# A change to a kernel

A Trainium2 kernel in raw Bass. Each change is traced through the code before it is run; then its result is given, and at the end why.

## The inputs

From the reference program:

~~~python
kernel_name = 'mk_adaln_attn_ffn_d1_seqx_r8_3a2bba'
~~~

The reference program's inputs, by name, type and shape:

~~~text
x: float32 [4, 256, 256]
fside_BxSxS_0: float32 [4, 256, 256]
cond_512: float32 [4, 64]
L0_cond_w: float32 [256]
L0_cond_u: float32 [256]
L0_attn_key: float32 [2, 256, 256]
L0_attn_value: float32 [2, 256, 256]
L0_attn_Wqkv: float32 [768, 256]
L0_attn_bqkv: float32 [768]
L0_attn_Wproj: float32 [256, 256]
L0_attn_bproj: float32 [256]
L0_cond2_w: float32 [256]
L0_cond2_u: float32 [256]
L0_ffn_gate_w: float32 [64, 256]
L0_ffn_gate_bias: float32 [64]
L0_ffn_w1: float32 [64, 64, 256]
L0_ffn_w2: float32 [64, 256, 64]
L0_ffn_shared_up: float32 [256, 256]
L0_ffn_shared_down: float32 [256, 256]
~~~

## The kernel

This version passes the check below. Parts that the changes do not touch are left out, as marked.

~~~python
from contextlib import ExitStack
import concourse.bass as bass
from concourse import mybir
P = 128
B, S, C = 4, 256, 256
TOK = B * S
KC = C // P
H, HD = 16, 16
HB = H // KC
QT = S // P
E, I = 64, 64
G, GT, TOPK = 8, 4, 6
EG = E // G
# ... lines 14 to 19 stand in the diff
MAXROW = 96
# ... lines 21 to 26 stand in the diff
F32 = mybir.dt.float32
F32R = mybir.dt.float32r
I32 = mybir.dt.int32
ALU = mybir.AluOpType
ACT = mybir.ActivationFunctionType
AX_X = mybir.AxisListType.X
V_W1, V_U1, V_W2, V_U2, V_BQ, V_BK, V_BP = (KC * n for n in range(7))
# ... lines 34 to 39 stand in the diff
        def sem(name):
            return ctx.enter_context(nc.semaphore(name))
        ps = ctx.enter_context(nc.psum_tensor("ps", [P, 8, 512], F32))
        x_sb = sb("x_sb", [P, KC, TOK])
        f_sb = sb("f_sb", [P, KC, TOK])
        vec = sb("vec", [P, NVEC])
        cond_sb = sb("cond_sb", [P, B, TD])
        wi = sb("wi", [P, KC, 3 * C])
        wo = sb("wo", [P, KC, C])
        gw = sb("gw", [P, KC, E])
# ... lines 50 to 59 stand in the diff
        tf = sb("tf", [P, B])
        thalf = sb("thalf", [P, B])
# ... lines 62 to 65 left out
        clip = sb("clip", [P, 4, KC, S])
        gkv = clip[:, 0:2]
        ex = sb("ex", [P, 4, KC, S])
# ... lines 69 to 74 left out
        den2 = sb("den2", [P, 3, KC, S])
        hid1 = sb("hid1", [P, KC, S])
        qk_hi = sb("qk_hi", [P, 2, KC, S], F32R)
        qk_lo = sb("qk_lo", [P, 2, KC, S], F32R)
        v_aug = sb("v_aug", [P, 2, QT, H, 32])
        fill = sb("fill", [P, S])
        q_st = sb("q_st", [P, SLOTS, HB, S], F32R)
        k_st = sb("k_st", [P, SLOTS, HB, S], F32R)
# ... lines 83 to 91 left out
        ex2 = sb("ex2", [P, KC, S])
        hid2 = sb("hid2", [P, KC, S])
        hid_hi = sb("hid_hi", [P, KC, TOK], F32R)
        hid_lo = sb("hid_lo", [P, KC, TOK], F32R)
# ... lines 96 to 113 left out
        masked = sb("masked", [P, QT, E + 2])
        etop = sb("etop", [P, QT, 8])
        erep = sb("erep", [P, QT, E + 2])
        wsel = sb("wsel", [P, QT, E])
        wsum = sb("wsum", [P, QT])
# ... lines 119 to 132 stand in the diff
        ld_vec, ld_w, ld_gate = sem("ld_vec"), sem("ld_w"), sem("ld_gate")
        fill_ready, ld_fill = sem("fill_ready"), sem("ld_fill")
# ... lines 135 to 143 stand in the diff
        ln1_ready, lnsum1_ready, rec1_ready, hid1_ready = sem("ln1_ready"), sem("lnsum1_ready"), sem("rec1_ready"), sem("hid1_ready")
        misc_full = [sem(f"misc_full{i}") for i in range(2)]
        misc_free = [sem(f"misc_free{i}") for i in range(2)]
        qk_hi_ready, qk_lo_ready, v_ready = sem("qk_hi_ready"), sem("qk_lo_ready"), sem("v_ready")
        s_ready, max_ready, nmax_hi_ready, nmax_lo_ready = sem("s_ready"), sem("max_ready"), sem("nmax_hi_ready"), sem("nmax_lo_ready")
        t_ready, prob_ready, pv_ready, o_raw_ready = sem("t_ready"), sem("prob_ready"), sem("pv_ready"), sem("o_raw_ready")
# ... lines 150 to 158 stand in the diff
            return (KC * b + half) % SLOTS
        def turn(b, half):
            return (KC * b + half) // SLOTS + 1
        def bank_s(n):
            return ps[:, n % 2, :].rearrange("p (t k) -> p t k", t=QT)
        def bank_t(n):
            return ps[:, 2 + n % 2, :].rearrange("p (t q) -> p t q", t=QT)
# ... lines 166 to 168 left out
        for b in range(B):
            nxt, last = b + 1 < B, b > 0
# ... lines 171 to 182 left out
        def job_bank(job):
            return ps[:, 6 + job_no[job] % 2, :]
# ... lines 185 to 190 left out
        def job_wait(eng, job):
            n = job_no[job]
# ... lines 193 to 202 stand in the diff
            return slice(b * S, (b + 1) * S)
        block = ctx.enter_context(nc.Block())
        @block.sync
        def _(sp):
            sp.dma_start(vec[:], vecs).then_inc(ld_vec, 16)
            sp.dma_start(cond_sb[:], cond.partition_broadcast(P)).then_inc(ld_vec, 16)
            for b in range(B):
                sp.dma_start(f_sb[:, :, tok(b)], fT[:, :, tok(b)]).then_inc(ld_f[b], 16)
                sp.dma_start(x_sb[:, :, tok(b)], xT[:, :, tok(b)]).then_inc(ld_x[b], 16)
                if b == 0:
                    sp.dma_start(wi[:], w_in).then_inc(ld_w, 16)
                    sp.dma_start(bvb[:], bv.partition_broadcast(P)).then_inc(ld_w, 16)
                    sp.dma_start(wo[:], w_out).then_inc(ld_w, 16)
                    sp.wait_ge(fill_ready, 2)
                    for st, r0, r1 in ((q_st, STACK, MAXROW), (k_st, STACK, MAXROW), (k_st, MAXROW, MAXROW + 2)):
                        sp.dma_start(st[r0:r1].rearrange("p n h s -> p (n h) s").bitcast(F32),
# ... lines 219 to 224 stand in the diff
                        sp.wait_ge(ready, 4 * b + 2 * w + 2)
                        sp.dma_start(qk_dram[w, b, :, n].rearrange("t d (h s) -> (d h) t s", s=S),
                                     part[:, w].bitcast(F32)).then_inc(st_qk[w], 16)
            def load_stack(w, b, half):
                n = slot(b, half)
                sp.wait_ge(st_qk[w], 32 * (b + 1))
                if turn(b, half) > 1:
                    sp.wait_ge(t_ready, HB * (KC * b + half - SLOTS + 1))
# ... lines 233 to 240 left out
            def load_rows(b, half):
                for n, (src, ready) in enumerate(((nmax_hi, nmax_hi_ready), (nmax_lo, nmax_lo_ready))):
                    sp.wait_ge(ready, KC * b + half + 1)
                    dst = q_st[MAXROW + n:MAXROW + n + 1, slot(b, half)]
                    sp.dma_start(dst.rearrange("p h (t q) -> p (h t) q", t=QT).bitcast(F32),
                                 src[:, half, :].bitcast(F32)).then_inc(ld_rows[slot(b, half)], 16)
# ... lines 247 to 250 left out
            for b in range(B):
# ... lines 252 to 255 left out
                        load_stack(w, b + 1, 0)
# ... lines 257 to 273 stand in the diff
                    sp.dma_start(out[:, oc, half * HT:(half + 1) * HT], res[:, oc, half, :]).then_inc(st_out, 16)
            sp.wait_ge(st_out, 16 * 2 * KC)
        @block.gpsimd
        def _(pool):
            g = nc.gpsimd
            g.memset(ident[:], 0.0).then_inc(pool_const, 1)
# ... lines 280 to 290 stand in the diff
                pool.wait_ge(ex_ready, 4 * b + 3)
                if b > 0:
                    pool.wait_ge(bwd_ready, 8 * b)
                g.tensor_tensor(ekv[:], ex[:, 0], f, ALU.mult).then_inc(pool_pre, 1)
                for n in range(2):
                    g.tensor_tensor(gk[:, n], gk[:, n], ex[:, 0], ALU.subtract).then_inc(pool_pre, 1)
                for n in range(2):
                    pool.wait_ge(pool_pre, 5 * b + 2 + n)
                    g.tensor_tensor(gkv[:, n], gk[:, n], f, ALU.mult).then_inc(pool_pre, 1)
# ... lines 300 to 325 left out
            for b in range(B):
# ... lines 327 to 333 left out
                if b > 0:
# ... lines 335 to 359 stand in the diff
            a.preload_act_table_set("natural_log_exp_and_others")
# ... lines 361 to 412 left out
            def evacuate_o_ch(b):
                job_wait(sc, ("oc", b))
                if b > 0:
                    n = job_no[("proj", b - 1)]
                    sc.wait_ge(misc_full[n % 2], n // 2 + 1)
                a.activation(o_ch[:], job_bank(("oc", b)).rearrange("p (t q) -> p t q", t=KC), ACT.Copy).then_inc(o_ch_ready, 1)
                sc.wait_ge(o_ch_ready, b + 1)
                sc.sem_inc(job_free(("oc", b)), 1)
            def second_exp(b):
                sc.wait_ge(clip2_ready, b + 1)
                a.activation(ex2[:], ex2[:], ACT.Exp, scale=-1.0).then_inc(ex2_ready, 1)
                sc.wait_ge(den_ready, 2 * b + 2)
                a.activation(den2[:, b % 3], den2[:, b % 3], ACT.Ln).then_inc(lne2_ready, 1)
                sc.wait_ge(ex2_ready, b + 1)
                a.activation(ex2[:], ex2[:], ACT.Ln, bias=1.0).then_inc(lne2_ready, 1)
            def second_rec(b):
                sc.wait_ge(lnsum2_ready, b + 1)
                a.activation(den2[:, b % 3], den2[:, b % 3], ACT.Exp, scale=-1.0).then_inc(rec2_ready, 1)
            def round_hidden(b):
                sc.wait_ge(hid2_ready, b + 1)
                a.activation(hid_hi[:, :, tok(b)], hid2[:], ACT.Copy).then_inc(hid_hi_ready, 1)
# ... lines 434 to 464 stand in the diff
            exponentials(1)
# ... lines 466 to 470 left out
            for b in range(B):
# ... lines 472 to 484 left out
                if b > 0:
                    evacuate_o_ch(b - 1)
# ... lines 487 to 494 stand in the diff
                if b > 0:
                    second_rec(b - 1)
# ... lines 497 to 500 left out
                if b > 0:
# ... lines 502 to 513 stand in the diff
                if b > 1:
                    evacuate_w(b - 2)
                if b + 3 < B:
                    exponentials(b + 3)
# ... lines 518 to 566 stand in the diff
            TT = v.tensor_tensor
            v.memset(fill[0:MAXROW], 0.0).then_inc(fill_ready, 1)
            v.memset(fill[MAXROW:P], 1.0).then_inc(fill_ready, 1)
# ... lines 570 to 577 stand in the diff
                    dve.wait_ge(ex_ready, 4 * b)
                    dve.wait_ge(esum_ready, 4 * b)
                f = f_sb[:, :, tok(b)]
                v.tensor_scalar(clip[:, 0], f, 30.0, None, ALU.min).then_inc(clip_ready, 1)
                for n, u in enumerate((V_U1, V_U2)):
                    for c in range(KC):
                        v.tensor_scalar(clip[:, 1 + n, c], f[:, c], vec[:, u + c:u + c + 1], 30.0,
                                        ALU.add, ALU.min).then_inc(clip_ready, 1)
                dve.wait_ge(ld_x[b], 16)
                v.tensor_scalar(clip[:, 3], x_sb[:, :, tok(b)], -41.0, None, ALU.max).then_inc(clip_ready, 1)
# ... lines 588 to 682 left out
            def normalise(b):
                for qt in range(QT):
                    job = ("ot", b, qt)
                    job_wait(dve, job)
                    src = job_bank(job).rearrange("p (h c) -> p h c", c=32)
                    if b > 0 and qt == 0:
                        n = job_no[("oc", b - 1)]
                        dve.wait_ge(misc_full[n % 2], n // 2 + 1)
                    v.reciprocal(rsum[:, qt], src[:, :, HD]).then_inc(rsum_ready, 1)
                    dve.wait_ge(rsum_ready, QT * b + qt + 1)
                    TT(o_tok[:, qt], src[:, :, 0:HD], rsum[:, qt].unsqueeze(2).broadcast_to([P, H, HD]),
                       ALU.mult).then_inc(o_tok_ready, 1)
                    dve.wait_ge(o_tok_ready, QT * b + qt + 1)
                    dve.sem_inc(job_free(job), 1)
            def residual(b):
                job = ("proj", b)
                job_wait(dve, job)
                for c in range(KC):
                    v.scalar_tensor_tensor(x1[:, c, tok(b)], job_bank(job)[:, c * S:(c + 1) * S],
                                           vec[:, V_BP + c:V_BP + c + 1], x_sb[:, c, tok(b)], ALU.add,
                                           ALU.add).then_inc(x1_ready, 1)
                dve.wait_ge(x1_ready, KC * (b + 1))
                dve.sem_inc(job_free(job), 1)
                if b > 0:
                    dve.wait_ge(lnsum2_ready, b)
                v.tensor_scalar(ex2[:], x1[:, :, tok(b)], -41.0, None, ALU.max).then_inc(clip2_ready, 1)
            def hidden2(b):
                dve.wait_ge(rec2_ready, b + 1)
                dve.wait_ge(numden_ready, 4 * b + 4)
                if b > 0:
                    dve.wait_ge(hid_hi_ready, b)
                    dve.wait_ge(hid_lo_ready, b)
                    n = job_no[("gate", b - 1)]
                    dve.wait_ge(misc_full[n % 2], n // 2 + 1)
                v.scalar_tensor_tensor(hid2[:], num2[:, b % 3], cfac[:, b:b + 1], den2[:, b % 3], ALU.mult,
                                       ALU.mult).then_inc(hid2_ready, 1)
            def router(b):
                count = [b * ROUTE_STEPS]
                def step(ins):
                    ins.then_inc(route, 1)
                    count[0] += 1
                def settled():
                    dve.wait_ge(route, count[0])
# ... lines 726 to 790 left out
                settled()
                step(v.tensor_reduce(wsum[:], wsel[:], AX_X, ALU.add))
                yield
                settled()
                step(v.tensor_scalar(wsum1[:], wsum[:], 1e-20, None, ALU.add))
                yield
                settled()
# ... lines 798 to 822 stand in the diff
            first_sums(1)
# ... lines 824 to 840 left out
            route_last = iter(())
            for b in range(B):
# ... lines 843 to 875 left out
                next(route_last, None)
                if b > 0:
                    residual(b - 1)
                if nxt2:
                    scans(b + 2, 0, 6, 8)
                if nxt:
# ... lines 882 to 890 stand in the diff
                    scans(b + 2, 1, 0, 6)
                if b > 0:
                    hidden2(b - 1)
# ... lines 894 to 896 left out
                    num_den(b + 2, 0)
# ... lines 898 to 966 stand in the diff
            def project(b, name):
# ... lines 968 to 970 left out
                w = "qkv".index(name) * C
                for t in range(KC):
                    for c in range(KC):
# ... lines 974 to 976 left out
                        last = mm(job_bank(job)[:, t * S:(t + 1) * S], weights, tokens, start=(c == 0),
                                  stop=(c == KC - 1))
                last.then_inc(job_sem(job), 1)
            def scores(b, h):
# ... lines 981 to 985 left out
                for qt in range(QT):
                    last = mm(bank_s(n)[:, qt], q_st[0:MAXROW, slot(b, h // HB), h % HB, qt * P:(qt + 1) * P],
# ... lines 988 to 1026 left out
            def turn_normalised(b):
# ... lines 1028 to 1030 left out
                for c in range(KC):
                    for qt in range(QT):
                        last = nc.tensor.transpose(job_bank(job)[:, c * S + qt * P:c * S + (qt + 1) * P],
                                                   o_tok[:, qt, c * HB:(c + 1) * HB].rearrange("p h d -> p (h d)"), ident[:])
                last.then_inc(job_sem(job), 1)
            def project_out(b):
                job = ("proj", b)
                job_begin(pe, job)
                pe.wait_ge(o_ch_ready, b + 1)
                for t in range(KC):
                    for c in range(KC):
                        last = mm(job_bank(job)[:, t * S:(t + 1) * S], wo[:, c, t * P:(t + 1) * P], o_ch[:, c, :],
                                  start=(c == 0), stop=(c == KC - 1))
                last.then_inc(job_sem(job), 1)
            def gate(b):
                job = ("gate", b)
                job_begin(pe, job)
                pe.wait_ge(ld_gate, 32)
                pe.wait_ge(hid2_ready, b + 1)
                for t in range(QT):
                    for c in range(KC):
                        last = mm(job_bank(job)[:, t * E:(t + 1) * E], hid2[:, c, t * P:(t + 1) * P], gw[:, c, :],
                                  start=(c == 0), stop=(c == KC - 1))
                last.then_inc(job_sem(job), 1)
# ... lines 1055 to 1063 stand in the diff
                project(0, name)
            pe.wait_ge(ident_ready, 1)
            pe.wait_ge(dve_const, 1)
            pe.wait_ge(ld_fill, 48)
            def second_half(b):
# ... lines 1069 to 1078 left out
                    values(b - 1, 2)
                scores(b, HB + 2)
# ... lines 1081 to 1114 stand in the diff
                second_half(b)
                if b + 1 < B:
# ... lines 1117 to 1141 left out
                if b + 1 < B:
# ... lines 1143 to 1153 stand in the diff
                    gate(b - 1)
                values(b, 1)
                if b > 1:
                    turn_weights(b - 2)
            for h in range(HB + 2, H):
# ... lines 1159 to 1215 stand in the diff
    from concourse.bass_utils import run_bass_kernel_spmd
# ... lines 1217 to 1221 left out
    wqkv = arr("L0_attn_Wqkv").reshape(KC, HB, 3, HD, C)
# ... lines 1223 to 1225 left out
    cols = [arr("L0_cond_w"), arr("L0_cond_u"), arr("L0_cond2_w"), arr("L0_cond2_u"), bqkv[0], bqkv[1],
            arr("L0_attn_bproj")]
    up = np.concatenate([arr("L0_ffn_shared_up"), arr("L0_ffn_w1").reshape(E * I, C)])
    down = np.concatenate([arr("L0_ffn_shared_down").T, arr("L0_ffn_w2").transpose(0, 2, 1).reshape(E * I, C)])
    up = up.reshape(NT, P, KC, P).transpose(0, 3, 2, 1).reshape(NT, P, C)
# ... lines 1231 to 1240 left out
        "tiles": np.concatenate([up, down.reshape(NT, P, C)], axis=2),
# ... lines 1242 to 1250 left out
~~~

## The check

Each version is built for the chip and then run in the instruction-level simulator with its race detector on. The run must end, and the outputs must be finite and agree with the reference within bounds. A version can fail by a data race, a semaphore race, a deadlock, NaN or inf, wrong values, a read of memory that it has not written, or a refusal by the build. The simulator fills memory that was never written with NaN and refuses most reads of bytes that still belong to an earlier tile. The race detector takes semaphore waits and drains, with what follows from them, as order. Queue order serves between TensorE's matmuls and transposes, except in the row-tile case below; on another engine it does not order a compute instruction's write after an earlier compute instruction's read, whatever the distance. It also counts as data races, when nothing orders them, two engines on one PSUM bank and 32-partition quadrant, reads included; two matmuls from different row tiles of one tiling mode into one bank and quadrant; and two Pool instructions in which different Q7 cores both read or both write the same 16 partitions, the cores being counted from each operand's start partition. A wait on an engine's compute instruction covers its earlier compute instructions. Most reads of SBUF or PSUM bytes last written under another tensor's name are refused, padding included.

## Change 1, to the kernel above

~~~diff
--- before.py
+++ after.py
@@ -14,6 +14,8 @@
 TILES = E * I // P
 SHARED = 256 // P
 NT = TILES + SHARED
+UNITS = 2 * NT
+HEAD = 18
 TD = 64
 ROLE = 4
 STACK = ROLE * HD
@@ -21,6 +23,7 @@
 HT = 512
 SCALE = float(HD) ** 0.5
 SLOTS = 3
+RING = 4
 PRING = 8
 BIG = 1.0e30
 NONE = -3.0e38
@@ -34,6 +37,7 @@
 NVEC = 7 * KC
 def bass_adaln_attn_ffn(nc, xT, fT, cond, vecs, w_in, w_out, gate_w, bv, gate_bias, tiles, out):
     qk_dram = nc.dram_tensor("qk_split", (2, B, KC, 2, HD, HB * S), F32, kind="Internal").ap()
+    gates = nc.dram_tensor("gates", (NT, 2, TOK), F32, kind="Internal").ap()
     with ExitStack() as ctx:
         def sb(name, shape, dt=F32):
             return ctx.enter_context(nc.sbuf_tensor(name, shape, dt))
@@ -50,10 +54,7 @@
         bvb = sb("bvb", [P, C])
         gbb = sb("gbb", [P, E])
         ident = sb("ident", [P, P])
-        selval = sb("selval", [P, P])
-        sel_i = sb("sel_i", [P, P], I32)
-        tile_i = sb("tile_i", [P, TILES], I32)
-        tile_no = sb("tile_no", [P, TILES])
+        unity = sb("unity", [2 * SHARED, TOK])
         tsum = sb("tsum", [P, B])
         tex = sb("tex", [P, B])
         tden = sb("tden", [P, B])
@@ -119,14 +120,13 @@
         wsum1 = sb("wsum1", [P, QT])
         wrec = sb("wrec", [P, QT])
         wful = sb("wful", [P, QT, E])
-        wsplit = sb("wsplit", [P, QT, 2 * E])
-        w_ch = sb("w_ch", [P, TOK], F32R)
-        raw = clip[:, 0:2].rearrange("p k c s -> p k (c s)")
-        t_hi = k_st[:, 2, 0:4].rearrange("p (k n) s -> p k (n s)", k=2)
-        t_lo = k_st[:, 2, 4:8].rearrange("p (k n) s -> p k (n s)", k=2)
-        sel = k_st[:, 0, 0].rearrange("p (k m) -> p k m", k=2)
+        w_ch = sb("w_ch", [E, TOK])
+        raw = clip[:].rearrange("p k c s -> p k (c s)")
+        spread = ex[:].rearrange("p k c s -> p k (c s)")
+        t_hi = k_st[:, 2].rearrange("p (k n) s -> p k (n s)", k=RING)
+        t_lo = q_st[:, 2].rearrange("p (k n) s -> p k (n s)", k=RING)
         relu, sq, act = (scan[:, 2 * n:2 * n + 2].rearrange("p k c s -> p k (c s)") for n in range(3))
-        act_hi, act_lo = (q_st[:, 2, 4 * n:4 * n + 4].rearrange("p (k n) s -> p k (n s)", k=2) for n in range(2))
+        act_hi, act_lo = (x[:].rearrange("p k c s -> p k (c s)") for x in (qk_hi, qk_lo))
         res = f_sb[:].rearrange("p c (k s) -> p c k s", k=2)
         ld_f = [sem(f"ld_f{b}") for b in range(B)]
         ld_x = [sem(f"ld_x{b}") for b in range(B)]
@@ -135,9 +135,11 @@
         st_qk = [sem(f"st_qk{w}") for w in range(2)]
         ld_stack = [sem(f"ld_stack{n}") for n in range(SLOTS)]
         ld_rows = [sem(f"ld_rows{n}") for n in range(SLOTS)]
-        ld_raw = [sem(f"ld_raw{i}") for i in range(2)]
+        ld_raw = [sem(f"ld_raw{i}") for i in range(RING)]
+        ld_spread = [sem(f"ld_spread{i}") for i in range(RING)]
+        unity_ready, st_unity, st_gates = sem("unity_ready"), sem("st_unity"), sem("st_gates")
         st_out = sem("st_out")
-        pool_const, dve_const, ident_ready, tile_no_ready = sem("pool_const"), sem("dve_const"), sem("ident_ready"), sem("tile_no_ready")
+        pool_const, dve_const, ident_ready = sem("pool_const"), sem("dve_const"), sem("ident_ready")
         tsum_ready, setup_exp, setup_step, decay_ready = sem("tsum_ready"), sem("setup_exp"), sem("setup_step"), sem("decay_ready")
         clip_ready, ex_ready, pool_pre, esum_ready = sem("clip_ready"), sem("ex_ready"), sem("pool_pre"), sem("esum_ready")
         fwd_ready, bwd_ready, numden_ready, den_ready = sem("fwd_ready"), sem("bwd_ready"), sem("numden_ready"), sem("den_ready")
@@ -150,9 +152,8 @@
         rsum_ready, o_tok_ready, o_ch_ready, x1_ready = sem("rsum_ready"), sem("o_tok_ready"), sem("o_ch_ready"), sem("x1_ready")
         clip2_ready, ex2_ready, lne2_ready, lnsum2_ready, rec2_ready = sem("clip2_ready"), sem("ex2_ready"), sem("lne2_ready"), sem("lnsum2_ready"), sem("rec2_ready")
         hid2_ready, hid_hi_ready, hid_lo_ready = sem("hid2_ready"), sem("hid_hi_ready"), sem("hid_lo_ready")
-        gex_ready, route, wsplit_ready, w_ch_ready = sem("gex_ready"), sem("route"), sem("wsplit_ready"), sem("w_ch_ready")
-        up_hi_ready, up_lo_ready, dn_hi_ready, dn_lo_ready = sem("up_hi_ready"), sem("up_lo_ready"), sem("dn_hi_ready"), sem("dn_lo_ready")
-        sel_ready, h_ready, wb_ready, relu_ready = sem("sel_ready"), sem("h_ready"), sem("wb_ready"), sem("relu_ready")
+        gex_ready, route, wful_ready, w_ch_ready = sem("gex_ready"), sem("route"), sem("wful_ready"), sem("w_ch_ready")
+        t_hi_ready, t_lo_ready, h_ready, relu_ready = sem("t_hi_ready"), sem("t_lo_ready"), sem("h_ready"), sem("relu_ready")
         sq_ready, act_ready, act_hi_ready, act_lo_ready = sem("sq_ready"), sem("act_ready"), sem("act_hi_ready"), sem("act_lo_ready")
         down_done, res_ready = sem("down_done"), sem("res_ready")
         def slot(b, half):
@@ -193,10 +194,8 @@
             eng.wait_ge(misc_full[n % 2], n // 2 + 1)
         def job_free(job):
             return misc_free[job_no[job] % 2]
-        def bank_h(half):
-            return ps[:, half, :]
-        def bank_w(half):
-            return ps[:, 6 + half, :]
+        def bank_h(k):
+            return ps[:, k, :]
         def bank_acc(oc, half):
             return ps[:, 2 + 2 * oc + half, :]
         def tok(b):
@@ -219,6 +218,23 @@
                                      fill[r0:r1].unsqueeze(1).broadcast_to([r1 - r0, SLOTS * HB, S])).then_inc(ld_fill, 16)
             sp.dma_start(gw[:], gate_w).then_inc(ld_gate, 16)
             sp.dma_start(gbb[:], gate_bias.partition_broadcast(P)).then_inc(ld_gate, 16)
+            sp.wait_ge(unity_ready, 1)
+            sp.dma_start(gates[0:SHARED].rearrange("t r s -> (t r) s"), unity[:]).then_inc(st_unity, 16)
+            def load_raw(t, k):
+                sp.dma_start(raw[:, k], tiles[t]).then_inc(ld_raw[k], 16)
+            def load_spread(half, t, k):
+                for r in range(2):
+                    sp.dma_start(spread[r * (P // 2):(r + 1) * (P // 2), k],
+                                 gates[t, r, half * HT:(half + 1) * HT].unsqueeze(0).broadcast_to([P // 2, HT])
+                                 ).then_inc(ld_spread[k], 16)
+            def store_gates(b):
+                sp.wait_ge(w_ch_ready, b + 1)
+                sp.dma_start(gates[SHARED:NT, :, tok(b)].rearrange("t r s -> (t r) s"), w_ch[:, tok(b)]).then_inc(st_gates, 16)
+            def load_unit(n, half, t, k):
+                sp.wait_ge(t_lo_ready, n - RING + 1)
+                load_raw(t, k)
+                sp.wait_ge(act_ready, n - RING + 1)
+                load_spread(half, t, k)
             def store_qk(b):
                 for w in range(2):
                     for n, (part, ready) in enumerate(((qk_hi, qk_hi_ready), (qk_lo, qk_lo_ready))):
@@ -257,17 +273,35 @@
                 if b + 1 == B:
                     sp.wait_ge(ex_ready, 4 * B)
                     sp.wait_ge(esum_ready, 4 * B)
-                    for i in range(2):
-                        sp.dma_start(raw[:, i, :], tiles[i]).then_inc(ld_raw[i], 16)
+                    for n in range(RING):
+                        load_raw(n, n)
                 load_rows(b, 1)
                 if b + 1 < B:
                     for w in range(2):
                         load_stack(w, b + 1, 1)
-            with sp.Fori(0, NT // 2 - 1) as i:
-                for k in range(2):
-                    sp.wait_ge(dn_hi_ready, 2 * i + k + 1)
-                    sp.wait_ge(dn_lo_ready, 2 * i + k + 1)
-                    sp.dma_start(raw[:, k, :], tiles[2 * i + k + 2]).then_inc(ld_raw[k], 16)
+            sp.wait_ge(st_unity, 16)
+            sp.wait_ge(lnsum1_ready, B)
+            sp.wait_ge(bwd_ready, 8 * B)
+            store_gates(0)
+            store_gates(1)
+            sp.wait_ge(st_gates, 32)
+            for n in range(RING):
+                load_spread(0, n, n)
+            for n in range(RING, HEAD + RING):
+                load_unit(n, 0, n, n % RING)
+                if n == 8:
+                    store_gates(2)
+            store_gates(3)
+            with sp.Fori(0, (NT - HEAD - RING) // RING) as i:
+                for k in range(RING):
+                    n = RING * i + HEAD + RING + k
+                    load_unit(n, 0, n, (HEAD + k) % RING)
+            sp.wait_ge(st_gates, 64)
+            with sp.Fori(0, NT // RING) as i:
+                for k in range(RING):
+                    load_unit(RING * i + NT + k, 1, RING * i + k, (NT + k) % RING)
+            for n in range(UNITS - NT % RING, UNITS):
+                load_unit(n, 1, n - NT, n % RING)
             for half in range(2):
                 for oc in range(KC):
                     sp.wait_ge(res_ready, 2 * half + oc + 1)
@@ -280,11 +314,7 @@
             pool.wait_ge(pool_const, 1)
             g.affine_select(out=ident[:], in_=ident[:], compare_op=ALU.not_equal, fill=1.0, base=0,
                             pattern=[[-1, P]], channel_multiplier=1).then_inc(ident_ready, 1)
-            g.iota(sel_i[:], pattern=[[-1, 2], [0, E]], base=0, channel_multiplier=1).then_inc(pool_const, 1)
-            g.iota(tile_i[:], pattern=[[2, TILES]], base=0, channel_multiplier=0).then_inc(pool_const, 1)
-            pool.wait_ge(pool_const, 3)
-            g.tensor_copy(selval[:], sel_i[:]).then_inc(pool_const, 1)
-            g.tensor_copy(tile_no[:], tile_i[:]).then_inc(tile_no_ready, 1)
+            g.memset(unity[:], 1.0).then_inc(unity_ready, 1)
             def products(b):
                 f = f_sb[:, :, tok(b)]
                 pool.wait_ge(ld_f[b], 16)
@@ -335,25 +365,15 @@
                     split_hidden(b - 1)
                 if b + 2 < B:
                     add_logs1(b + 2)
-            def square(n, half):
+            def square(n, k):
                 pool.wait_ge(relu_ready, n + 1)
-                g.tensor_tensor(sq[:, half], relu[:, half], relu[:, half], ALU.mult).then_inc(sq_ready, 1)
-            for n in range(2 * SHARED):
-                k = n % SHARED
-                if n >= SHARED:
-                    pool.wait_ge(act_hi_ready, n - 1)
-                    pool.wait_ge(act_lo_ready, n - 1)
-                square(n, k)
-                pool.wait_ge(act_hi_ready, n + 1)
-                g.tensor_tensor(act_lo[:, k], sq[:, k], act_hi[:, k].bitcast(F32), ALU.subtract).then_inc(act_lo_ready, 1)
-            for half in range(2):
-                pool.wait_ge(act_lo_ready, 2 * (SHARED - 1) + half + 1)
-                pool.wait_ge(act_hi_ready, 2 * (SHARED - 1) + half + 1)
-                square(2 * SHARED + half, half)
-            with pool.Fori(1, TILES) as t:
-                for half in range(2):
-                    pool.wait_ge(act_ready, 2 * (t - 1) + half + 1)
-                    square(2 * (t + SHARED) + half, half)
+                g.tensor_tensor(sq[:, k], relu[:, k], relu[:, k], ALU.mult).then_inc(sq_ready, 1)
+            square(0, 0)
+            square(1, 1)
+            with pool.Fori(1, NT) as i:
+                for k in range(2):
+                    pool.wait_ge(act_ready, 2 * i + k - 1)
+                    square(2 * i + k, k)
         @block.scalar
         def _(sc):
             a = nc.scalar
@@ -434,31 +454,30 @@
             def gate_exp(b):
                 job = ("gate", b)
                 job_wait(sc, job)
-                if b > 0:
-                    sc.wait_ge(wsplit_ready, 2 * b)
                 a.activation(gex[:], job_bank(job)[:, 0:QT * E].rearrange("p (t e) -> p t e", t=QT), ACT.Exp,
                              scale=-1.0).then_inc(gex_ready, 1)
                 sc.wait_ge(gex_ready, b + 1)
                 sc.sem_inc(job_free(job), 1)
             def evacuate_w(b):
                 job_wait(sc, ("wt", b))
-                a.activation(w_ch[:, tok(b)], job_bank(("wt", b))[:, 0:S], ACT.Copy).then_inc(w_ch_ready, 1)
+                a.activation(w_ch[:, tok(b)], job_bank(("wt", b))[0:E, 0:S], ACT.Copy).then_inc(w_ch_ready, 1)
                 sc.wait_ge(w_ch_ready, b + 1)
                 sc.sem_inc(job_free(("wt", b)), 1)
-            def split_up(k):
-                sc.wait_ge(ld_raw[k], 16)
-                a.activation(t_hi[:, k, 0:C], raw[:, k, 0:C], ACT.Copy).then_inc(up_hi_ready, 1)
-            def split_down(k):
-                a.activation(t_hi[:, k, C:2 * C], raw[:, k, C:2 * C], ACT.Copy).then_inc(dn_hi_ready, 1)
-            def rectify(n, half):
+            def split_hi(n, k, turns):
+                sc.wait_ge(ld_raw[k], 16 * turns)
+                if not isinstance(n, int) or n >= RING:
+                    sc.wait_ge(down_done, n - RING + 1)
+                a.activation(t_hi[:, k], raw[:, k], ACT.Copy).then_inc(t_hi_ready, 1)
+            def rectify(n, k):
                 sc.wait_ge(h_ready, n + 1)
-                a.activation(relu[:, half], bank_h(half), ACT.Relu).then_inc(relu_ready, 1)
-            def round_act(n, half):
-                sc.wait_ge(act_ready, n - 2 * SHARED + 1)
-                a.activation(act_hi[:, half], act[:, half], ACT.Copy).then_inc(act_hi_ready, 1)
-            def round_shared(n, half):
-                sc.wait_ge(sq_ready, n + 1)
-                a.activation(act_hi[:, half], sq[:, half], ACT.Copy).then_inc(act_hi_ready, 1)
+                if not isinstance(n, int) or n >= 2:
+                    sc.wait_ge(sq_ready, n - 1)
+                a.activation(relu[:, k], bank_h(k), ACT.Relu).then_inc(relu_ready, 1)
+            def round_act(n, k):
+                sc.wait_ge(act_ready, n + 1)
+                if not isinstance(n, int) or n >= 2:
+                    sc.wait_ge(down_done, n - 1)
+                a.activation(act_hi[:, k], act[:, k], ACT.Copy).then_inc(act_hi_ready, 1)
             exponentials(0)
             log_den(0)
             reciprocal1(0)
@@ -487,8 +506,8 @@
                 probabilities(b, 2, 6)
                 negate_max(b, 1)
                 if b + 1 == B:
-                    split_up(0)
-                    split_up(1)
+                    split_hi(0, 0, 1)
+                    split_hi(1, 1, 1)
                 if b > 0:
                     second_exp(b - 1)
                 probabilities(b, 6, 7)
@@ -502,12 +521,8 @@
                     round_hidden(b - 1)
                 if b + 1 == B:
                     probabilities(b, HB, HB + 2)
-                if b + 1 == B:
-                    rectify(0, 0)
                 if b > 0:
                     gate_exp(b - 1)
-                if b + 1 == B:
-                    rectify(1, 1)
                 if b + 2 < B:
                     reciprocal1(b + 2)
                 evacuate_o(b, 1)
@@ -518,49 +533,36 @@
             probabilities(B - 1, HB + 2, HB + 4)
             probabilities(B - 1, HB + 4, H)
             evacuate_o(B - 1, 2)
-            split_down(0)
             evacuate_o(B - 1, 3)
-            round_shared(0, 0)
-            split_down(1)
-            round_shared(1, 1)
-            evacuate_o_ch(B - 1)
-            evacuate_w(B - 2)
-            second_exp(B - 1)
-            second_rec(B - 1)
-            round_hidden(B - 1)
-            gate_exp(B - 1)
-            for k in range(2):
-                sc.wait_ge(sq_ready, k + 1)
-                rectify(2 + k, k)
-                sc.wait_ge(ld_raw[k], 32)
-                a.activation(t_hi[:, k, 0:C], raw[:, k, 0:C], ACT.Copy).then_inc(up_hi_ready, 1)
-            for k in range(2):
-                sc.wait_ge(down_done, k + 1)
-                round_shared(2 + k, k)
-            evacuate_w(B - 1)
-            def tile(t, k, split=True, up_wait=None):
-                if split:
-                    sc.wait_ge(ld_raw[1 - k], up_wait)
-                    sc.wait_ge(h_ready, 2 * t)
-                    a.activation(t_hi[:, 1 - k, 0:C], raw[:, 1 - k, 0:C], ACT.Copy).then_inc(up_hi_ready, 1)
-                if isinstance(t, int) and t == SHARED:
-                    sc.wait_ge(down_done, 2 * SHARED - 1)
-                else:
-                    sc.wait_ge(down_done, 2 * (t - 1))
-                split_down(k)
-                for half in range(2):
-                    sc.wait_ge(sq_ready, 2 * (t - 1) + half + 1)
-                    rectify(2 * t + half, half)
-                for half in range(2):
-                    sc.wait_ge(down_done, 2 * (t - 1) + half + 1)
-                    round_act(2 * t + half, half)
-            tile(2, 0, split=False)
-            tile(3, 1, up_wait=48)
-            with sc.Fori(2, NT // 2 - 1) as i:
-                tile(2 * i, 0, up_wait=16 * i + 16)
-                tile(2 * i + 1, 1, up_wait=16 * i + 32)
-            tile(NT - 2, 0, up_wait=16 * (NT // 2))
-            tile(NT - 1, 1, split=False)
+            for n in range(HEAD):
+                rectify(n, n % 2)
+                if n == 1:
+                    evacuate_o_ch(B - 1)
+                if n == 3:
+                    second_exp(B - 1)
+                if n == 4:
+                    second_rec(B - 1)
+                if n == 5:
+                    round_hidden(B - 1)
+                if n == 6:
+                    gate_exp(B - 1)
+                if n > 0:
+                    round_act(n - 1, (n - 1) % 2)
+                split_hi(n + 2, (n + 2) % RING, (n + 2) // RING + 1)
+                if n == 3:
+                    evacuate_w(B - 2)
+                if n == 14:
+                    evacuate_w(B - 1)
+            with sc.Fori(0, (UNITS - 2 - HEAD) // RING) as i:
+                for k in range(RING):
+                    n = RING * i + HEAD + k
+                    rectify(n, k % 2)
+                    round_act(n - 1, (k + 1) % 2)
+                    split_hi(n + 2, (HEAD + k + 2) % RING, i + (HEAD + k + 2) // RING + 1)
+            for n in range(UNITS - 2, UNITS):
+                rectify(n, n % 2)
+                round_act(n - 1, (n - 1) % 2)
+            round_act(UNITS - 1, 1)
         @block.vector
         def _(dve):
             v = nc.vector
@@ -570,8 +572,6 @@
             v.memset(v_aug[:, :, :, :, HD:32], 1.0).then_inc(dve_const, 1)
             v.memset(gsum[:, :, G:G + 4], NONE).then_inc(dve_const, 1)
             v.memset(masked[:, :, E:E + 2], NONE).then_inc(dve_const, 1)
-            dve.wait_ge(pool_const, 4)
-            v.tensor_scalar(selval[E:P, :], selval[E:P, :], float(-E), None, ALU.add).then_inc(dve_const, 1)
             def clips(b):
                 dve.wait_ge(ld_f[b], 16)
                 if b > 0:
@@ -798,25 +798,17 @@
                 step(v.reciprocal(wrec[:], wsum1[:]))
                 yield
                 settled()
-                for t in range(QT):
-                    step(v.tensor_scalar(wful[:, t], wsel[:, t], wrec[:, t:t + 1], 2.5, ALU.mult, ALU.mult))
-                yield
-                assert count[0] == (b + 1) * ROUTE_STEPS, count[0]
-                settled()
                 if b > 0:
                     n = job_no[("wt", b - 1)]
                     dve.wait_ge(misc_full[n % 2], n // 2 + 1)
-                v.tensor_copy(wsplit[:, :, 0:E].bitcast(F32R), wful[:]).then_inc(wsplit_ready, 1)
-                yield
-                dve.wait_ge(wsplit_ready, 2 * b + 1)
-                TT(wsplit[:, :, E:2 * E].bitcast(F32R), wful[:], wsplit[:, :, 0:E], ALU.subtract).then_inc(wsplit_ready, 1)
-                yield
-            ROUTE_STEPS = 34
-            def split_up(k):
-                TT(t_lo[:, k, 0:C], raw[:, k, 0:C], t_hi[:, k, 0:C].bitcast(F32), ALU.subtract).then_inc(up_lo_ready, 1)
-            def split_down(k):
-                TT(t_lo[:, k, C:2 * C], raw[:, k, C:2 * C], t_hi[:, k, C:2 * C].bitcast(F32),
-                   ALU.subtract).then_inc(dn_lo_ready, 1)
+                for t in range(QT):
+                    v.tensor_scalar(wful[:, t], wsel[:, t], wrec[:, t:t + 1], 2.5, ALU.mult, ALU.mult).then_inc(wful_ready, 1)
+                yield
+                assert count[0] == (b + 1) * ROUTE_STEPS, count[0]
+            ROUTE_STEPS = 32
+            def split_lo(n, k):
+                dve.wait_ge(t_hi_ready, n + 1)
+                TT(t_lo[:, k], raw[:, k], t_hi[:, k].bitcast(F32), ALU.subtract).then_inc(t_lo_ready, 1)
             scans(0, 0, 0, 4)
             scans(0, 1, 0, 4)
             scans(0, 0, 4, 8)
@@ -882,9 +874,8 @@
                     add_v_bias(b + 1)
                 low_max(b, 1)
                 if b + 1 == B:
-                    for k in range(2):
-                        dve.wait_ge(up_hi_ready, k + 1)
-                        split_up(k)
+                    for n in range(2):
+                        split_lo(n, n)
                 for _ in route_last:
                     pass
                 if nxt2:
@@ -898,69 +889,64 @@
                 if b + 3 < B:
                     clips(b + 3)
                 route_last = router(b - 1) if b > 0 else iter(())
-            def select(t, k):
-                v.tensor_scalar(sel[:, k], selval[:], tile_no[:, bass.ds(t, 1)], None, ALU.is_equal).then_inc(sel_ready, 1)
-            for _ in route_last:
-                pass
-            dve.wait_ge(dn_hi_ready, 1)
-            split_down(0)
-            normalise(B - 1)
-            dve.wait_ge(dn_hi_ready, 2)
-            split_down(1)
-            residual(B - 1)
-            dve.wait_ge(lne2_ready, 2 * B)
-            TT(den2[:, (B - 1) % 3], den2[:, (B - 1) % 3], ex2[:], ALU.add).then_inc(lnsum2_ready, 1)
-            hidden2(B - 1)
-            dve.wait_ge(hid_hi_ready, B)
-            TT(hid_lo[:, :, tok(B - 1)], hid2[:], hid_hi[:, :, tok(B - 1)].bitcast(F32),
-               ALU.subtract).then_inc(hid_lo_ready, 1)
-            def gated(n, half):
+            def gated(n, k, s, turns):
                 dve.wait_ge(sq_ready, n + 1)
-                dve.wait_ge(wb_ready, n - 2 * SHARED + 1)
-                dve.wait_ge(act_lo_ready, n - 1)
-                TT(act[:, half], sq[:, half], bank_w(half), ALU.mult).then_inc(act_ready, 1)
-            def low_act(n, half):
+                dve.wait_ge(ld_spread[s], 32 * turns)
+                if not isinstance(n, int) or n >= 2:
+                    dve.wait_ge(act_hi_ready, n - 1)
+                    dve.wait_ge(act_lo_ready, n - 1)
+                TT(act[:, k], sq[:, k], spread[:, s], ALU.mult).then_inc(act_ready, 1)
+            def low_act(n, k):
                 dve.wait_ge(act_hi_ready, n + 1)
-                TT(act_lo[:, half], act[:, half], act_hi[:, half].bitcast(F32), ALU.subtract).then_inc(act_lo_ready, 1)
-            dve.wait_ge(tile_no_ready, 1)
-            dve.wait_ge(dve_const, 4)
-            route_last = router(B - 1)
-            for n in range(5):
-                next(route_last, None)
-            dve.wait_ge(up_hi_ready, 3)
-            split_up(0)
-            for _ in route_last:
-                pass
-            select(0, 0)
-            dve.wait_ge(up_hi_ready, 4)
-            split_up(1)
-            def tile(t, k, split=True, pick=True):
-                if split:
-                    dve.wait_ge(up_hi_ready, t + 2)
-                    split_up(1 - k)
-                if pick:
-                    if not isinstance(t, int) or t > SHARED:
-                        dve.wait_ge(wb_ready, 2 * (t - SHARED))
-                    select(t - SHARED + 1, 1 - k)
-                dve.wait_ge(dn_hi_ready, t + 1)
-                split_down(k)
-                for half in range(2):
-                    gated(2 * t + half, half)
-                for half in range(2):
-                    dve.wait_ge(down_done, 2 * (t - 1) + half + 1)
-                    low_act(2 * t + half, half)
-            tile(2, 0, split=False)
-            tile(3, 1)
-            with dve.Fori(2, NT // 2 - 1) as i:
-                tile(2 * i, 0)
-                tile(2 * i + 1, 1)
-            tile(NT - 2, 0)
-            tile(NT - 1, 1, split=False, pick=False)
-            for half in range(2):
-                dve.wait_ge(down_done, 2 * NT - 1 + half)
+                TT(act_lo[:, k], act[:, k], act_hi[:, k].bitcast(F32), ALU.subtract).then_inc(act_lo_ready, 1)
+            def result(half):
+                dve.wait_ge(down_done, (half + 1) * NT)
                 for oc in range(KC):
                     TT(res[:, oc, half], bank_acc(oc, half), x1[:, oc, half * HT:(half + 1) * HT],
                        ALU.add).then_inc(res_ready, 1)
+            for _ in route_last:
+                pass
+            normalise(B - 1)
+            route_last = router(B - 1)
+            for n in range(HEAD):
+                if n > 0:
+                    low_act(n - 1, (n - 1) % 2)
+                gated(n, n % 2, n % RING, n // RING + 1)
+                split_lo(n + 2, (n + 2) % RING)
+                if n == 1:
+                    residual(B - 1)
+                if n == 3:
+                    dve.wait_ge(lne2_ready, 2 * B)
+                    TT(den2[:, (B - 1) % 3], den2[:, (B - 1) % 3], ex2[:], ALU.add).then_inc(lnsum2_ready, 1)
+                if n == 4:
+                    hidden2(B - 1)
+                if n == 5:
+                    dve.wait_ge(hid_hi_ready, B)
+                    TT(hid_lo[:, :, tok(B - 1)], hid2[:], hid_hi[:, :, tok(B - 1)].bitcast(F32),
+                       ALU.subtract).then_inc(hid_lo_ready, 1)
+                if n >= 6:
+                    for _ in range(3):
+                        next(route_last, None)
+            assert next(route_last, None) is None
+            def loop(first, units):
+                with dve.Fori(0, units // RING) as i:
+                    for k in range(RING):
+                        n = RING * i + first + k
+                        low_act(n - 1, (first + k + 1) % 2)
+                        gated(n, (first + k) % 2, (first + k) % RING, i + (first + k) // RING + 1)
+                        split_lo(n + 2, (first + k + 2) % RING)
+            loop(HEAD, NT - HEAD)
+            for n in range(NT, NT + RING):
+                low_act(n - 1, (n - 1) % 2)
+                gated(n, n % 2, n % RING, n // RING + 1)
+                split_lo(n + 2, (n + 2) % RING)
+            result(0)
+            loop(NT + RING, NT - RING - 2)
+            for n in range(UNITS - 2, UNITS):
+                low_act(n - 1, (n - 1) % 2)
+                gated(n, n % 2, n % RING, n // RING + 1)
+            low_act(UNITS - 1, 1)
+            result(1)
         @block.tensor
         def _(pe):
             mm = nc.tensor.matmul
@@ -1055,9 +1041,9 @@
             def turn_weights(b):
                 job = ("wt", b)
                 job_begin(pe, job)
-                pe.wait_ge(wsplit_ready, 2 * (b + 1))
+                pe.wait_ge(wful_ready, 2 * (b + 1))
                 for t in range(QT):
-                    last = nc.tensor.transpose(job_bank(job)[:, t * P:(t + 1) * P], wsplit[:, t], ident[:])
+                    last = nc.tensor.transpose(job_bank(job)[0:E, t * P:(t + 1) * P], wful[:, t], ident[:])
                 last.then_inc(job_sem(job), 1)
             pe.wait_ge(ld_w, 48)
             for name in "qkv":
@@ -1081,34 +1067,26 @@
                 scores(b, HB + 3)
                 if b > 0:
                     values(b - 1, 3)
-            def up(k, half, slot, parts=(0, 1)):
-                cols = slice(parts[0] * S, (parts[-1] + 1) * S)
+            def up(n, half, k, s):
+                pe.wait_ge(t_lo_ready, n + 1)
+                if not isinstance(n, int) or n >= 2:
+                    pe.wait_ge(relu_ready, n - 1)
                 for c in range(KC):
-                    w_hi, w_lo = (w[:, k, c * P:(c + 1) * P] for w in (t_hi, t_lo))
-                    x_hi, x_lo = (x[:, c, half * HT:(half + 1) * HT][:, cols] for x in (hid_hi, hid_lo))
-                    mm(bank_h(slot)[:, cols], w_hi, x_hi, start=(c == 0), stop=False)
-                    mm(bank_h(slot)[:, cols], w_hi, x_lo, start=False, stop=False)
-                    last = mm(bank_h(slot)[:, cols], w_lo, x_hi, start=False, stop=(c == KC - 1))
-                if parts[-1] == 1:
-                    last.then_inc(h_ready, 1)
-            def shared_up(n, parts=(0, 1)):
-                if parts[0] == 0:
-                    pe.wait_ge(up_lo_ready, n % 2 + 1)
-                    if n >= 2:
-                        pe.wait_ge(relu_ready, n - 1)
-                up(n % 2, n // 2, n % 2, parts)
-            def down(k, half, slot, first=False, final=False):
+                    w_hi, w_lo = (w[:, s, c * P:(c + 1) * P] for w in (t_hi, t_lo))
+                    x_hi, x_lo = (x[:, c, half * HT:(half + 1) * HT] for x in (hid_hi, hid_lo))
+                    mm(bank_h(k), w_hi, x_hi, start=(c == 0), stop=False)
+                    mm(bank_h(k), w_hi, x_lo, start=False, stop=False)
+                    last = mm(bank_h(k), w_lo, x_hi, start=False, stop=(c == KC - 1))
+                last.then_inc(h_ready, 1)
+            def down(n, half, k, s, first=False, final=False):
+                pe.wait_ge(act_lo_ready, n + 1)
                 for oc in range(KC):
-                    w_hi, w_lo = (w[:, k, C + oc * P:C + (oc + 1) * P] for w in (t_hi, t_lo))
+                    w_hi, w_lo = (w[:, s, C + oc * P:C + (oc + 1) * P] for w in (t_hi, t_lo))
                     acc = bank_acc(oc, half)
-                    mm(acc, w_hi, act_hi[:, slot], start=first, stop=False, skip_group_check=True)
-                    mm(acc, w_hi, act_lo[:, slot], start=False, stop=False, skip_group_check=True)
-                    last = mm(acc, w_lo, act_hi[:, slot], start=False, stop=final, skip_group_check=True)
+                    mm(acc, w_hi, act_hi[:, k], start=first, stop=False, skip_group_check=True)
+                    mm(acc, w_hi, act_lo[:, k], start=False, stop=False, skip_group_check=True)
+                    last = mm(acc, w_lo, act_hi[:, k], start=False, stop=final, skip_group_check=True)
                 last.then_inc(down_done, 1)
-            def shared_down(n):
-                pe.wait_ge(dn_lo_ready, n % 2 + 1)
-                pe.wait_ge(act_lo_ready, n + 1)
-                down(n % 2, n // 2, n % 2, first=(n % 2 == 0))
             scores(0, 0)
             scores(0, 1)
             for b in range(B):
@@ -1143,11 +1121,6 @@
                     scores(b + 1, 0)
                     scores(b + 1, 1)
                 else:
-                    pe.wait_ge(hid_lo_ready, 2)
-                    pe.wait_ge(hid_hi_ready, 2)
-                    pe.wait_ge(max_ready, H * B)
-                    shared_up(0)
-                    shared_up(1)
                     shifted_scores(b, HB)
                     shifted_scores(b, HB + 1)
                 if b > 0:
@@ -1159,57 +1132,43 @@
                 shifted_scores(B - 1, h)
             values(B - 1, 2)
             values(B - 1, 3)
+            pe.wait_ge(hid_lo_ready, 2)
+            pe.wait_ge(hid_hi_ready, 2)
+            pe.wait_ge(max_ready, H * B)
+            up(0, 0, 0, 0)
             turn_out(B - 1)
-            shared_down(0)
+            up(1, 0, 1, 1)
             turn_normalised(B - 1)
-            project_out(B - 1)
-            turn_weights(B - 2)
-            shared_down(1)
-            def spread(k, half):
-                mm(bank_w(half), sel[:, k], w_ch[:, half * HT:(half + 1) * HT], start=True,
-                   stop=True).then_inc(wb_ready, 1)
-            def step(t, k):
-                pe.wait_ge(up_lo_ready, t + 1)
-                for half in range(2):
-                    pe.wait_ge(relu_ready, 2 * (t - 1) + half + 1)
-                    up(k, half, half)
-                    if half == 0:
-                        pe.wait_ge(sel_ready, t - SHARED + 1)
-                    pe.wait_ge(act_ready, 2 * (t - SHARED - 1) + half + 1)
-                    spread(k, half)
-                pe.wait_ge(dn_lo_ready, t)
-                for half in range(2):
-                    pe.wait_ge(act_lo_ready, 2 * (t - 1) + half + 1)
-                    down(1 - k, half, half)
-            pe.wait_ge(hid_lo_ready, B - 1)
-            pe.wait_ge(hid_hi_ready, B - 1)
-            shared_up(2, (0,))
-            shared_up(3, (0,))
-            gate(B - 1)
+            for n in range(2, HEAD):
+                up(n, 0, n % 2, n % RING)
+                if n == 2:
+                    project_out(B - 1)
+                    turn_weights(B - 2)
+                if n == 6:
+                    gate(B - 1)
+                if n == 14:
+                    turn_weights(B - 1)
+                down(n - 2, 0, n % 2, (n - 2) % RING, first=(n == 2))
+            with pe.Fori(0, (NT - HEAD) // RING) as i:
+                for k in range(RING):
+                    n = RING * i + HEAD + k
+                    up(n, 0, k % 2, (HEAD + k) % RING)
+                    down(n - 2, 0, k % 2, (HEAD + k - 2) % RING)
             pe.wait_ge(hid_lo_ready, B)
             pe.wait_ge(hid_hi_ready, B)
-            shared_up(2, (1,))
-            shared_up(3, (1,))
-            pe.wait_ge(up_lo_ready, SHARED + 1)
-            pe.wait_ge(relu_ready, 3)
-            up(0, 0, 0)
-            shared_down(2)
-            pe.wait_ge(relu_ready, 4)
-            up(0, 1, 1)
-            turn_weights(B - 1)
-            shared_down(3)
-            pe.wait_ge(w_ch_ready, B)
-            pe.wait_ge(sel_ready, 1)
-            for half in range(2):
-                spread(0, half)
-            step(3, 1)
-            with pe.Fori(2, NT // 2) as i:
-                step(2 * i, 0)
-                step(2 * i + 1, 1)
-            pe.wait_ge(dn_lo_ready, NT)
-            for half in range(2):
-                pe.wait_ge(act_lo_ready, 2 * (NT - 1) + half + 1)
-                down(1, half, half, final=True)
+            for n in range(NT, NT + 2):
+                up(n, 1, n % 2, n % RING)
+                down(n - 2, 0, n % 2, (n - 2) % RING, final=(n == NT + 1))
+            for n in range(NT + 2, NT + 2 + RING):
+                up(n, 1, n % 2, n % RING)
+                down(n - 2, 1, n % 2, (n - 2) % RING, first=(n == NT + 2))
+            with pe.Fori(0, (NT - 2 - RING) // RING) as i:
+                for k in range(RING):
+                    n = RING * i + NT + 2 + RING + k
+                    up(n, 1, k % 2, (NT + 2 + k) % RING)
+                    down(n - 2, 1, k % 2, (NT + k) % RING)
+            for n in range(UNITS - 2, UNITS):
+                down(n, 1, n % 2, n % RING, final=(n == UNITS - 1))
 def kernel(**inputs):
     import numpy as np
     import concourse.bacc as bacc
~~~

### Trace

1. Hunks in order.
- Constants: TILES=32, SHARED=2, NT=34, UNITS=68, HEAD=18, RING=4.
- DRAM `gates` (34,2,1024) is new. `unity` [4,1024] is added; selval, sel_i, tile_i, tile_no and wsplit go.
- `w_ch` becomes [64,1024] F32. `raw` is all of clip, `spread` all of ex, t_hi is k_st slot 2, t_lo is q_st slot 2, act_hi/act_lo are qk_hi/qk_lo.
- Semaphores: ld_raw[4], ld_spread[4], unity/gates stores, t_hi/t_lo, wful_ready.
- SP: unity store, gate stores, a ring of loads. Pool: one square loop. ACT: gate_exp loses a wait, new unit loop. DVE: router tail, gated, split_lo, result. PE: turn_weights, up/down, new schedule on banks 0,1 and 2..5.

2. SP counts. The static loop covers n=4..21, the first Fori (12/4=3 trips) 22..33, the second (8 trips) 34..65, the tail 66,67. Slots: (HEAD+k)%4 equals (22+k)%4, and (34+k)%4 is n%4. Tile index for half 1 is n-34, so 0..33. All units are loaded once.

3. Gate data. `gates[SHARED:NT,:,tok(b)]` has 32*2=64 rows, equal to w_ch's 64; row 2j+r holds expert 2j+r, and partitions 64r..64r+63 of tile j+2 receive it. Tiles 0,1 get 1.0 from unity. Half 0 reads columns 0..511, so batches 0 and 1. `sp.wait_ge(st_gates, 32)` follows exactly two stores and the third is issued later, so 32 is a full count. The 64 wait follows all four. Stores 2 and 3 touch columns 512 and up, disjoint from half-0 reads. `st_unity` is waited at 16.

4. Is clip free for four raw slots? `clips(b)` rewrites all of clip after `ex_ready 4*b` and `esum_ready 4*b`; SP waits the same with B. Covered. Is ex free? Pool reads of ex[:,0] and gk lie before its last `esum_ready` increment, and `lnsum1_ready B`, `bwd_ready 8*B`, `esum_ready 4*B` are all waited. The definition of gk and the readers in lines 588-682 are left out; the printed lines show no later reader.

5. Slot 2. slot(b,half)=(2b+half)%3; the indices 0..7 reach 2 last at b=2, half 1. `split_hi(0,0,1)` stands after `probabilities(b,2,6)` of b=3, which follows every batch-2 probability, so PE has finished with slot 2. DVE's t_lo write waits `t_hi_ready`, which carries that order. Size: 8*256=2048 is 4 slots of 512.

6. qk_hi reused as act_hi. The last reader is the store DMA of batch 3; `load_stack` waits `st_qk >= 128`. `round_act(0)` needs act_ready 1, hence ld_spread, hence SP past that wait. Ordered.

7. Ring of t_hi/t_lo. Unit 4: `down_done >= 1`, so down(0) is complete, and up(0) before it. Unit 67 needs 64, down(63). Raw slot: `t_lo_ready n-3`, and the t_lo wait covers the t_hi read. Spread slot: `act_ready n-3`; 32 per turn from two DMAs, and the next pair is not issued before the first was consumed.

8. relu/sq/act, two slots. rectify(n) waits sq_ready n-1; square waits act_ready `2*i+k-1`, first 1 for n=2, last 66 for n=67. gated(n) waits act_hi_ready and act_lo_ready n-1. round_act(n) waits down_done n-1, so down(n-2). low_act follows act_hi_ready n+1, which carries the same. Clean.

9. PSUM. bank_h 0,1: `max_ready, H*B` frees scores, then relu_ready n-1. Accumulators 2,4 are first written by down(0), which needs act_lo_ready 1, so ACT is past its last probabilities and evacuate_o. Banks 3,5 start at n=36. result(0) reads 2,4 after down_done 34 while PE writes 0,1,3,5. Jobs keep 6,7 alone; their order ot, oc, proj, wt2, gate, wt3 equals the old order, so job_no fits.

10. Loop counts. PE: 2..17, Fori 18..33, 34,35, 36..39, Fori 7 trips 40..67, downs 66,67. ACT: 0..17, 12 trips 18..65, 66,67; turn i+(20+k)//4+1 is right for n+2. DVE: 0..17, 18..33, 34..37, 38..65, 66,67. First flags: down(0) and down(34); final: 33 and 67.

11. Removed wait in gate_exp: can ACT overwrite gex while router(b-1) reads it? gate(b) waits hid2_ready b+1, and hidden2(b) stands on DVE after route_last is exhausted (in the loop, and before normalise for the last). Ordered. wful rewriting waits for the previous wt job, placed before both writes.

12. Deadlock around the head. residual(3) at DVE unit 1 needs proj at PE n=2: up(2) needs t_lo 3 from DVE unit 0, and o_ch from ACT unit 1. Closed. Unit 3: second_exp needs clip2 from DVE unit 1; lne2 then serves DVE unit 3. second_rec (ACT 4) needs lnsum2 (DVE 3). hidden2 (DVE 4), round_hidden (ACT 5), gate (PE 6), gate_exp (ACT 6), router (DVE 6). Each asks only for work ahead of it. store_gates(2) after load 8 needs evacuate_w(2) at ACT unit 3, and SP has fed those units.

13. turn_weights(3) at PE n=14 stands before down(12). DVE unit 14's split_lo(16) needs split_hi(16), which needs down_done 13, that is down(12). So the router must reach its wful writes by unit 13: units 6..13 give 8*3=24 next calls. The generator has four segments printed at its tail; lines 726-790 are left out. A segment takes at least three lines there (settled, step, yield), so 65 lines with loops over QT and wrapped calls hold about 18 to 20 if no yield sits inside a loop, a total near 23. It probably fits, without much room. `assert next(route_last, None) is None` would not catch leftovers, since yields give None too, but 36 calls exceed 33 possible segments of at least one step each.

14. Operands. fp32 transpose of wful [128,64] into [0:64,128] of PSUM suits w_ch on partitions 0..63. Pool touches no PSUM. Partition slices 0:64 and 64:128 serve the DMAs. SBUF grows by 4096-2304=1792 bytes; the total cannot be formed.

15. Weighing. No ordering fault appears in printed lines. The main danger is a hang at PE n=14 if the router has more than 24 segments; next come SBUF space and a late ex reader in unseen lines. The riskiest new access is the spread load over ex, closed by `sp.wait_ge(lnsum1_ready, B)` and `sp.wait_ge(bwd_ready, 8 * B)`. The forecast is a pass.

Verdict before the run: it passes the check (chance of passing: 73 in 100).

### Result

The version passed the check. It also gave the right result on a Trainium2 chip.

## Why change 1 passed

A near version deadlocked:

~~~text
DeadlockException: Deadlock detected!
simulate(): machine quiescent with 8 timeline(s) still parked — deadlock:
  Core 0: ACT waits for SP, SP waits for ACT.
  The program has branches, so an instruction said to be still to come may never run.
  Core 0: ACT is stuck at I-1079 (EventSemaphore, just before kernel.py:469): ld_raw0 (Sem121) is 16 and must be >= 32. SP I-212 (DMACopy, kernel.py:224) would add 16, but comes 1 instruction after I-210, where SP is stuck; 6 more instructions would add to it.
[cut]
~~~

From that version to this one:

~~~diff
--- before.py
+++ after.py
@@ -288,7 +288,8 @@
             for n in range(RING):
                 load_spread(0, n, n)
-            store_gates(2)
             for n in range(RING, HEAD + RING):
                 load_unit(n, 0, n, n % RING)
+                if n == 8:
+                    store_gates(2)
             store_gates(3)
             with sp.Fori(0, (NT - HEAD - RING) // RING) as i:
~~~

The easiest break is the SP queue's place for `store_gates(2)`, because SP also feeds the tiles that ACT must split before it can evacuate the weights SP waits for.

`store_gates(2)` waits `w_ch_ready` 3, given by `evacuate_w(B - 2)` in ACT's n = 3. Before it, ACT runs `split_hi(4, 0, 2)` in n = 2, which waits `ld_raw[0]` 32, and `split_hi(5, 1, 2)` in n = 3. The near version issued `store_gates(2)` before `load_unit(4, ...)`. SP waited for ACT, while ACT waited for the load behind that wait. The message says this: `ld_raw0` "is 16 and must be >= 32", with the SP DMACopy that would add 16 standing after SP's stuck instruction.

Here `if n == 8:` puts the store after loads 4 to 8. `load_unit(8)` already waits `act_ready` 5. That is `gated(4)`, which needs `square` of unit 4 and so `rectify(4)`, queued on ACT after `evacuate_w(2)`. The store's wait adds no cycle. `store_gates(3)` follows `load_unit(21)`, whose `act_ready` 18 needs `rectify(17)`, past `evacuate_w(3)` at n = 14. The rule, that an engine's waits block everything queued behind them, comes from the code and the message.

The trace in hindsight. The forecast was right. Step 12 decided it: "store_gates(2) after load 8 needs evacuate_w(2) at ACT unit 3, and SP has fed those units". It did not work out that the `act_ready` 5 wait already implies the evacuation. Step 13 rested on the router's left-out lines and a guess of about 23 segments; the passing run settles that the router does not hang PE at n = 14, and the build settles the SBUF space of step 14. Steps 4 and 9 leaned on unseen readers of `ex` and the unseen `job_no` order; the simulator pass found no race there.

To carry over. When a store that waits on another engine is placed in the same queue as a ring of loads, list the loads that engine must receive before it reaches the awaited increment, and check that all of them are issued ahead of the store.
